# A change to a kernel

A Trainium2 kernel in Tile for eight cores. Each change is traced through the code before it is run; then its result is given, and at the end why.

## The inputs

From the reference program:

~~~python
kernel_name = 'mk_xattn_seq_d1_seqx_r4_61881b'
~~~

The reference program's inputs, by name, type and shape, before any split over the cores:

~~~text
x: bfloat16 [8, 512, 320]
ctx_2048: bfloat16 [8, 1601, 512]
fside_Bx4x4_0: bfloat16 [8, 4, 4]
L0_xattn_w_q: bfloat16 [320, 320]
L0_xattn_w_k: bfloat16 [512, 320]
L0_xattn_w_v: bfloat16 [512, 320]
L0_xattn_w_k_ip: bfloat16 [512, 320]
L0_xattn_w_v_ip: bfloat16 [512, 320]
L0_xattn_w_out: bfloat16 [320, 320]
L0_xattn_b_out: bfloat16 [320]
~~~

## The kernel

This version passes the check below.

~~~python
import numpy as np
import ml_dtypes
import concourse.bass as bass
import concourse.tile as tile
from concourse import mybir
from concourse.libnrt import get_dma_mask_from_physical, logical_to_physical_core_id
from concourse.libnrt import PhysicalAddress
BF = mybir.dt.bfloat16
F32 = mybir.dt.float32
ALU = mybir.AluOpType
ACTF = mybir.ActivationFunctionType
AX = mybir.AxisListType
H, DH, D, C = 20, 16, 320, 512
NQ, NK, NIP = 512, 1593, 8
NT = 12
KPAD = 1664
SHIFT = -20.0
LOW, HIGH = 1e-25, 1e30
TRI = [128, 128, 64]
STAGES = [[2 * k, 2 * k + 1] for k in range(6)]
REST = 6
def input_shard_spec():
    ax = ("core_a", "core_b", "hbm")
    return {
        "x": (ax, None, None),
        "ctx_2048": (ax, None, None),
        "fside_Bx4x4_0": (ax, None, None),
    }
def _constants():
    p = np.arange(128)
    c = np.zeros((128, 32), np.float32)
    c[:, 0:2] = ((p[:, None] % 32) // 16 == np.arange(2)).astype(np.float32)
    c[:, 4:12] = (p[:, None] // 16 == np.arange(8)).astype(np.float32)
    c[:, 12] = p % 32
    c[:, 13:17] = p[:, None] // 32 + 4 * np.arange(4)
    c[:, 17] = (p < 57).astype(np.float32)
    c[:, 18] = ((p >= 64) & (p < 121)).astype(np.float32)
    return c
def kernel(tc, ins, outs):
    nc = tc.nc
    x, ctx, bbox = ins["x"], ins["ctx_2048"], ins["fside_Bx4x4_0"]
    wq, wk, wv = ins["L0_xattn_w_q"], ins["L0_xattn_w_k"], ins["L0_xattn_w_v"]
    wki, wvi = ins["L0_xattn_w_k_ip"], ins["L0_xattn_w_v_ip"]
    wo, bo = ins["L0_xattn_w_out"], ins["L0_xattn_b_out"]
    out = outs[0]
    V, S, P, T = nc.vector, nc.scalar, nc.gpsimd, nc.tensor
    table = nc.inline_tensor(_constants(), name="consts_tab")
    eye = nc.inline_tensor(np.eye(128, dtype=ml_dtypes.bfloat16), name="eye_tab")
    from contextlib import ExitStack
    with ExitStack() as st:
        pool = st.enter_context(tc.tile_pool(name="keep", bufs=1))
        wpool = st.enter_context(tc.tile_pool(name="work", bufs=2))
        pst = ExitStack()
        ppool = pst.enter_context(tc.tile_pool(name="probs", bufs=29))
        ps_s = st.enter_context(tc.psum_pool(name="ps_s", bufs=2))
        ps_p = st.enter_context(tc.psum_pool(name="ps_p", bufs=2))
        every = [pool.tile([128, 8, D], BF, name=f"every{q}") for q in range(4)]
        res = [pool.tile([128, D], BF, name=f"res{q}") for q in range(4)]
        cst = pool.tile([128, 32], F32, name="cst")
        ident = pool.tile([128, 128], BF, name="ident")
        xs = pool.tile([128, 4, D], BF, name="xs")
        cxg = [ppool.tile([128, 3, C], BF, name="cx", tag="pr") for _ in range(5)]
        cx = lambda t: cxg[t // 3][:, t % 3, :]
        zero = pool.tile([128, 512], BF, name="zero")
        wq_s = pool.tile([128, 3, 384], BF, name="wq_s")
        wk_s = pool.tile([128, 4, 384], BF, name="wk_s")
        wv_s = pool.tile([128, 4, D], BF, name="wv_s")
        wki_s = pool.tile([128, 4, D], BF, name="wki_s")
        wvi_s = pool.tile([128, 4, D], BF, name="wvi_s")
        wo_s = pool.tile([128, 3, D], BF, name="wo_s")
        wo_p = pool.tile([128, 3, D], BF, name="wo_p")
        bo_s = pool.tile([128, D], BF, name="bo_s")
        bb_s = pool.tile([128, 16], BF, name="bb_s")
        def ctx_load(eng, a, b):
            eng.dma_start(out=cxg[a // 3][:, a % 3:a % 3 + b - a, :], in_=ctx[0, a * 128:b * 128, :].rearrange("(t p) c -> p t c", p=128))
        nc.sync.dma_start(out=xs[:, 0, :], in_=x[0, 0:128, :])
        nc.scalar.dma_start(out=ident[:], in_=eye[:, :])
        ctx_load(nc.scalar, 0, 2)
        nc.gpsimd.dma_start(out=cst[:], in_=table[:, :])
        nc.sync.dma_start(out=wq_s[:, 0:2, 0:D], in_=wq[0:256, :].rearrange("(t p) d -> p t d", p=128))
        nc.scalar.dma_start(out=wk_s[:, :, 0:D], in_=wk[:, :].rearrange("(t p) d -> p t d", p=128))
        nc.sync.dma_start(out=wq_s[0:64, 2, 0:D], in_=wq[256:320, :])
        ctx_load(nc.sync, 2, 3)
        ctx_load(nc.sync, 3, 6)
        ctx_load(nc.sync, 6, 9)
        ctx_load(nc.sync, 9, 12)
        nc.sync.dma_start(out=cxg[4][0:65, 0, :], in_=ctx[0, 1536:1601, :])
        nc.sync.dma_start(out=xs[:, 1:4, :], in_=x[0, 128:512, :].rearrange("(t p) d -> p t d", p=128))
        nc.sync.dma_start(out=wv_s[:], in_=wv[:, :].rearrange("(t p) d -> p t d", p=128))
        nc.sync.dma_start(out=wki_s[:], in_=wki[:, :].rearrange("(t p) d -> p t d", p=128))
        nc.sync.dma_start(out=wvi_s[:], in_=wvi[:, :].rearrange("(t p) d -> p t d", p=128))
        nc.sync.dma_start(out=wo_s[:, 0:2, :], in_=wo[0:256, :].rearrange("(t p) d -> p t d", p=128))
        nc.sync.dma_start(out=wo_s[0:64, 2, :], in_=wo[256:320, :])
        xT = pool.tile([128, 3, NQ], BF, name="xT")
        QT = pool.tile([128, 3, NQ], BF, name="QT")
        QM = [pool.tile([128, 3, 2, 128], BF, name=f"QM{q}") for q in range(4)]
        cxT = pool.tile([128, 4, KPAD], BF, name="cxT")
        cipT = pool.tile([128, 4, NIP], BF, name="cipT")
        KT = pool.tile([128, 3, KPAD], BF, name="KT")
        KP = pool.tile([128, 3, 128], BF, name="KP")
        VA = pool.tile([128, 13, H, 32], BF, name="VA")
        xb = pool.tile([128, 4, D], F32, name="xb")
        on2 = [pool.tile([128, 3, 4, 32], BF, name=f"on{k}") for k in range(2)]
        warm = pool.tile([128, 1], F32, name="warm")
        V.memset(zero[:], 0.0)
        V.memset(warm[:], 0.0)
        every_out = out.rearrange("b (t p) d -> p t b d", p=128)
        with tc.manual_schedule(engines={mybir.EngineType.PE, mybir.EngineType.Activation, mybir.EngineType.DVE}):
            S.activation(out=warm[:], in_=warm[:], func=ACTF.Exp)
            P.tensor_copy(out=wq_s[:, 0:2, 320:384], in_=wq_s[:, 0:2, 256:320])
            P.tensor_copy(out=wq_s[0:64, 2, 320:384], in_=wq_s[0:64, 2, 256:320])
            P.tensor_copy(out=wk_s[:, :, 320:384], in_=wk_s[:, :, 256:320])
            P.memset(cxT[:, :, 1593:1600], 0.0)
            P.memset(cxT[:, :, 1657:1664], 0.0)
            P.memset(KP[:], 0.0)
            for t in range(13):
                P.memset(VA[:, t, :, :], 1.0)
            P.memset(wo_p[:], 0.0)
            wo_v = wo.rearrange("(u hh d) n -> u hh d n", u=5, hh=4)
            for hh in range(4):
                for k in range(2):
                    P.dma_start(out=wo_p[32 * hh + 16 * k:32 * hh + 16 * k + 16, 0:3 - k, :], in_=wo_v[k::2, hh].rearrange("u d n -> d u n"))
            for k in range(2):
                P.memset(on2[k][:], 0.0)
            P.dma_start(out=bo_s[:], in_=bo.rearrange("(o d) -> o d", o=1).broadcast_to([128, D]))
            P.dma_start(out=bb_s[:], in_=bbox[0].rearrange("(o m) c -> o (m c)", o=1).broadcast_to([128, 16]))
            wt = ps_s.tile([128, 3, 512], F32, name="wt", tag="sc")[:, 0, :]
            def heat(n):
                for _ in range(n):
                    T.matmul(wt, lhsT=zero[:, 0:128], rhs=zero[:], start=True, stop=True)
            def x_T(t, n):
                pt = ps_p.tile([128, 3, 2, 128], BF, name="pt", tag="pp")
                for k in range(n):
                    for c in range(3):
                        T.transpose(pt[0:TRI[c], c, k, :], xs[:, t + k, c * 128:c * 128 + TRI[c]], ident[:])
                w = n * 128
                V.tensor_copy(out=xT[:, 0:2, t * 128:t * 128 + w], in_=pt[:, 0:2, 0:n, :].rearrange("p c k q -> p c (k q)"))
                V.tensor_copy(out=xT[0:64, 2, t * 128:t * 128 + w], in_=pt[0:64, 2, 0:n, :].rearrange("p k q -> p (k q)"))
            def ctx_T(t, early=False):
                pt = ps_p.tile([128, 2, 4, 128], BF, name="pt", tag="pp")
                if t == NT:
                    for c in range(4):
                        T.transpose(pt[:, 0, c, 0:65], cx(t)[0:65, c * 128:(c + 1) * 128], ident[0:65, 0:65])
                    V.tensor_copy(out=cxT[:, :, 1536:1593], in_=pt[:, 0, :, 0:57])
                    V.tensor_copy(out=cxT[:, :, 1600:1657], in_=pt[:, 0, :, 0:57])
                    V.tensor_copy(out=cipT[:], in_=pt[:, 0, :, 57:65])
                    return
                for k in range(2):
                    if early:
                        heat(1)
                    if early and k:
                        pt = ps_p.tile([128, 2, 4, 128], BF, name="pt", tag="pp")
                    for c in range(4):
                        T.transpose(pt[:, k, c, :], cx(t + k)[:, c * 128:(c + 1) * 128], ident[:])
                    if early and k == 0:
                        S.activation(out=cxT[:, :, t * 128:(t + 1) * 128], in_=pt[:, 0], func=ACTF.Copy)
                    elif early:
                        V.tensor_copy(out=cxT[:, :, (t + 1) * 128:(t + 2) * 128], in_=pt[:, 1])
                if not early:
                    V.tensor_copy(out=cxT[:, :, t * 128:(t + 2) * 128].rearrange("p c (t k) -> p t c k", t=2), in_=pt[:])
            def q_proj(g, lo, hi):
                n = hi - lo
                pq = ps_p.tile([128, 512], F32, name="pq", tag="pp")
                for c in range(3):
                    T.matmul(pq[:, 0:n], lhsT=wq_s[0:TRI[c], c, g * 128:(g + 1) * 128], rhs=xT[0:TRI[c], c, lo:hi], start=c == 0, stop=c == 2)
                V.tensor_copy(out=QT[:, g, lo:hi], in_=pq[:, 0:n])
                if lo == 0:
                    masks(0, g)
            def masks(qb, g):
                for hb in range(2):
                    V.tensor_scalar(out=QM[qb][:, g, hb, :], in0=QT[:, g, qb * 128:(qb + 1) * 128],
                                    scalar1=cst[:, hb:hb + 1], scalar2=None, op0=ALU.mult)
            def k_proj(s, g):
                lo, n = s * 256, 256 if s < REST else 128
                pk = ps_p.tile([128, 512], F32, name="pk", tag="pp")
                for c in range(4):
                    T.matmul(pk[:, 0:n], lhsT=wk_s[:, c, g * 128:(g + 1) * 128], rhs=cxT[:, c, lo:lo + n], start=c == 0, stop=c == 3)
                V.tensor_copy(out=KT[:, g, lo:lo + n], in_=pk[:, 0:n])
                if s == REST:
                    for r in range(4):
                        V.tensor_copy(out=KP[32 * r:32 * r + 32, g, 64 * (r % 2):64 * (r % 2) + 64], in_=pk[32 * r:32 * r + 32, 0:64])
            def v_proj(t):
                pv = ps_p.tile([128, D], F32, name="pv", tag="pp")
                for c in range(4):
                    T.matmul(pv[:], lhsT=cxT[:, c, t * 128:(t + 1) * 128], rhs=wv_s[:, c, :], start=c == 0, stop=c == 3)
                V.tensor_copy(out=VA[:, t, :, 0:16], in_=pv[:].rearrange("p (h d) -> p h d", h=H))
                if t == NT:
                    va = VA[:, t, :, :].rearrange("p (u k b) d -> p u k b d", k=2, b=2)
                    for k in range(2):
                        V.tensor_scalar(out=va[:, :, k, :, :], in0=va[:, :, k, :, :],
                                        scalar1=cst[:, 17 + k:18 + k], scalar2=None, op0=ALU.mult)
            def bank_list(qb):
                r = []
                for s in range(6):
                    for g in range(2):
                        for k in range(4):
                            r.append((qb, [(g, k, 2 * s), (g, k, 2 * s + 1)]))
                    if s % 2:
                        for k in range(4):
                            t = 2 * s - 2 + 2 * (k // 2)
                            r.append((qb, [(2, k, t), (2, k, t + 1)]))
                r += [(qb, [(0, 0, NT), (1, 0, NT)]), (qb, [(0, 2, NT), (1, 2, NT)]), (qb, [(2, 0, NT), (2, 0, NT)])]
                return r
            banks = []
            for qb in range(4):
                banks += bank_list(qb)
            chunks = []
            k = 0
            while k < len(banks):
                n = 3
                chunks.append(list(range(k, min(k + n, len(banks)))))
                k += n
            where = {}
            def s_mm(ci, ch):
                n = len(ch)
                ps = ps_s.tile([128, 3, 2, 256], F32, name="sc", tag="sc")
                pr = ppool.tile([128, 3, 4, 128], BF, name="pr", tag="pr")
                for j in range(2):
                    for i, b in enumerate(ch):
                        qb, sl = banks[b]
                        g, r, t = sl[j]
                        if t == NT:
                            rows = slice(32 * r, 32 * r + 64)
                            lhsT = KP[rows, g, :]
                        else:
                            rows = slice(32 * r, 32 * r + 32)
                            lhsT = KT[rows, g, t * 128:(t + 1) * 128]
                        T.matmul(ps[:, i, j, :], lhsT=lhsT, rhs=QM[qb][rows, g, :, :].rearrange("p h q -> p (h q)"), start=True, stop=True,
                                 tile_position=(rows.start, 0))
                S.activation(out=pr[:, 0:n, :, :].rearrange("p n h q -> p n (h q)"), in_=ps[:, 0:n, :, :].rearrange("p n j q -> p n (j q)"),
                             func=ACTF.Exp, bias=SHIFT, scale=0.25)
                for i, b in enumerate(ch):
                    where[b] = (pr, i, ci)
            acc = {}
            seen = set()
            def av(bs):
                for j in range(2):
                    todo = []
                    for b in bs:
                        qb, sl = banks[b]
                        pr, i, _ = where[b]
                        g, r, t = sl[j]
                        if t == NT and g == 2 and j:
                            continue
                        for rr in ((r, r + 1) if t == NT else (r,)):
                            for hb in range(2):
                                todo.append((8 * g + 2 * (rr % 2 if g == 2 else rr) + hb, t, pr[:, i, 2 * j + hb, :]))
                    for h, t, rhs in todo:
                        u, hh = h // 4, h % 4
                        if (qb, u == 4) not in acc:
                            acc[qb, u == 4] = ps_p.tile([128, 1 if u == 4 else 4, 128], F32, name="acc", tag="pp")
                        a, col = acc[qb, u == 4], u % 4
                        key = (qb, u == 4, hh)
                        T.matmul(a[32 * hh:32 * hh + 32, col, :], lhsT=VA[:, t, h, :], rhs=rhs,
                                 start=key not in seen, stop=True, skip_group_check=True, tile_position=(0, 32 * hh))
                        seen.add(key)
            PI = pool.tile([128, 2, NQ], BF, name="PI")
            VWo = pool.tile([128, 2, D], BF, name="VWo")
            bdk = pool.tile([128, 3, 8, NIP], BF, name="bdk")
            bdv = pool.tile([128, 3, 8, NIP], BF, name="bdv")
            sip = pool.tile([128, 4, H, NIP], F32, name="sip")
            mx = pool.tile([128, 4, H], F32, name="mx")
            pn = pool.tile([128, 4, H, NIP], BF, name="pn")
            mk = pool.tile([128, 4, 8], F32, name="mk")
            def ip_kv(w, bd):
                if True:
                    pk = ps_p.tile([128, 3, NIP], F32, name="pki", tag="pp")
                    for g in range(3):
                        for c in range(4):
                            T.matmul(pk[0:TRI[g], g, :], lhsT=w[:, c, g * 128:g * 128 + TRI[g]], rhs=cipT[:, c, :],
                                     start=c == 0, stop=c == 3)
                    for g in range(3):
                        n = TRI[g]
                        V.tensor_tensor(out=bd[0:n, g, :, :], in0=pk[0:n, g, :].unsqueeze(1).broadcast_to([n, 8, NIP]),
                                        in1=cst[0:n, 4:12].unsqueeze(2).broadcast_to([n, 8, NIP]), op=ALU.mult)
            def ip_mask():
                bx = wpool.tile([128, 4, 4], F32, name="bx")
                V.tensor_copy(out=bx[:], in_=bb_s[:].rearrange("p (m c) -> p m c", m=4))
                V.tensor_scalar(out=bx[:, :, 0:3:2], in0=bx[:, :, 0:3:2], scalar1=31.0, scalar2=None, op0=ALU.mult)
                V.tensor_scalar(out=bx[:, :, 1:4:2], in0=bx[:, :, 1:4:2], scalar1=15.0, scalar2=None, op0=ALU.mult)
                inx = wpool.tile([128, 4], F32, name="inx")
                tmp = wpool.tile([128, 4], F32, name="tmp4")
                V.tensor_scalar(out=inx[:], in0=bx[:, :, 0], scalar1=cst[:, 12:13], scalar2=None, op0=ALU.is_le)
                V.tensor_scalar(out=tmp[:], in0=bx[:, :, 2], scalar1=cst[:, 12:13], scalar2=None, op0=ALU.is_ge)
                V.tensor_tensor(out=inx[:], in0=inx[:], in1=tmp[:], op=ALU.mult)
                iny = wpool.tile([128, 4, 4], F32, name="iny")
                tm2 = wpool.tile([128, 4, 4], F32, name="tm2")
                yb = cst[:, 13:17].unsqueeze(2).broadcast_to([128, 4, 4])
                V.tensor_tensor(out=iny[:], in0=yb, in1=bx[:, :, 1].unsqueeze(1).broadcast_to([128, 4, 4]), op=ALU.is_ge)
                V.tensor_tensor(out=tm2[:], in0=yb, in1=bx[:, :, 3].unsqueeze(1).broadcast_to([128, 4, 4]), op=ALU.is_le)
                V.tensor_tensor(out=iny[:], in0=iny[:], in1=tm2[:], op=ALU.mult)
                V.tensor_tensor(out=iny[:], in0=iny[:], in1=inx[:].unsqueeze(1).broadcast_to([128, 4, 4]), op=ALU.mult)
                anyb = wpool.tile([128, 4], F32, name="anyb")
                V.tensor_reduce(out=anyb[:], in_=iny[:], axis=AX.X, op=ALU.max)
                V.tensor_scalar(out=mk[:, :, 0:4], in0=anyb[:].unsqueeze(2).broadcast_to([128, 4, 4]), scalar1=-10000.0, scalar2=None, op0=ALU.mult)
                V.tensor_scalar(out=mk[:, :, 4:8], in0=iny[:], scalar1=10000.0, scalar2=-10000.0, op0=ALU.mult, op1=ALU.add)
            def ip_score(qb):
                pi = ps_p.tile([128, H, NIP], F32, name="pi", tag="pp")
                for g in range(3):
                    n = TRI[g]
                    T.matmul(pi[:, 8 * g:8 * g + n // 16, :].rearrange("p h j -> p (h j)"), lhsT=QT[0:n, g, qb * 128:(qb + 1) * 128],
                             rhs=bdk[0:n, g, 0:n // 16, :].rearrange("p h j -> p (h j)"), start=True, stop=True)
                V.scalar_tensor_tensor(out=sip[:, qb, :, :], in0=pi[:], scalar=0.25,
                                       in1=mk[:, qb, :].unsqueeze(1).broadcast_to([128, H, NIP]), op0=ALU.mult, op1=ALU.add)
            def ip_max():
                V.tensor_reduce(out=mx[:], in_=sip[:], axis=AX.X, op=ALU.max)
                V.tensor_tensor(out=sip[:], in0=sip[:], in1=mx[:].unsqueeze(3).broadcast_to([128, 4, H, NIP]), op=ALU.subtract)
            def ip_exp():
                S.activation(out=sip[:], in_=sip[:], func=ACTF.Exp)
            def ip_norm():
                V.tensor_reduce(out=mx[:], in_=sip[:], axis=AX.X, op=ALU.add)
                V.reciprocal(out=mx[:], in_=mx[:])
                V.tensor_tensor(out=pn[:], in0=sip[:], in1=mx[:].unsqueeze(3).broadcast_to([128, 4, H, NIP]), op=ALU.mult)
            def ip_T(c, n):
                pt = ps_p.tile([128, 512], BF, name="pt", tag="pp")
                for qb in range(4):
                    T.transpose(pt[0:n, qb * 128:(qb + 1) * 128],
                                pn[:, qb, 16 * c:16 * c + n // 8, :].rearrange("p h j -> p (h j)"), ident[:])
                V.tensor_copy(out=PI[0:n, c, :], in_=pt[0:n, :])
            def ip_vwo(g):
                n = TRI[g]
                o, m = ((0, 64), (64, 64), (0, 32))[g]
                pw = ps_p.tile([128, D], F32, name="pw", tag="pp")
                T.matmul(pw[o:o + m, :], lhsT=bdv[0:n, g, 0:n // 16, :].rearrange("p h j -> p (h j)"), rhs=wo_s[0:n, g, :], start=True, stop=True)
                V.tensor_copy(out=VWo[o:o + m, g // 2, :], in_=pw[o:o + m, :])
            def xb_add():
                for t in range(4):
                    P.tensor_tensor(out=xb[:, t, :], in0=xs[:, t, :], in1=bo_s[:], op=ALU.add)
            oTs = {}
            us = {}
            lall = pool.tile([128, 4, 20], F32, name="lall")
            fmine = pool.tile([1, 16], F32, name="fmine")
            fall = pool.tile([1, 8, 16], F32, name="fall")
            fbad = pool.tile([1, 1], mybir.dt.int32, name="fbad")
            ones = pool.tile([128, 1], BF, name="ones")
            P.memset(ones[:], 1.0)
            P.memset(fmine[:], 1.0)
            pos = {}
            def fin_a(qb, last):
                if qb not in us:
                    us[qb] = wpool.tile([128, 5, 4, 32], F32, name="u")
                u = us[qb]
                lo, hi = (4, 5) if last else (0, 4)
                V.transpose(u[:, lo:hi, :, :].rearrange("p u a d -> p (u a d)"), acc[qb, last][:].rearrange("p u q -> p (u q)"))
                V.tensor_copy(out=lall[:, qb, lo * 4:hi * 4], in_=u[:, lo:hi, :, 16])
                rl = wpool.tile([128, 5, 4, 1], F32, name="rl")
                V.reciprocal(out=rl[:, lo:hi], in_=u[:, lo:hi, :, 16:17])
                on = on2[qb % 2]
                for k in range(1 if last else 2):
                    V.tensor_tensor(out=on[:, lo // 2:(hi + 1) // 2, :, 16 * k:16 * k + 16], in0=u[:, lo + k:hi:2, :, 0:16],
                                    in1=rl[:, lo + k:hi:2].broadcast_to([128, (hi - lo + 1) // 2, 4, 16]), op=ALU.mult)
                if qb not in oTs:
                    oTs[qb] = wpool.tile([128, 3, 128], BF, name="oT")
                lo, hi = (2, 3) if last else (0, 2)
                V.transpose(oTs[qb][:, lo:hi, :].rearrange("p u q -> p (u q)"), on[:, lo:hi].rearrange("p u a d -> p (u a d)"))
            def fin_ip(qb):
                po = pos[qb] = ps_p.tile([128, D], F32, name="po", tag="pp")
                qs = slice(qb * 128, (qb + 1) * 128)
                T.matmul(po[:], lhsT=PI[:, 0, qs], rhs=VWo[:, 0, :], start=True, stop=False)
                T.matmul(po[:], lhsT=PI[0:32, 1, qs], rhs=VWo[0:32, 1, :], start=False, stop=False)
            def fin_b(qb):
                fin_ip(qb)
                oT, po = oTs[qb], pos[qb]
                for u in range(3):
                    T.matmul(po[:], lhsT=oT[:, u, :], rhs=wo_p[:, u, :], start=False, stop=u == 2)
                V.tensor_tensor(out=res[qb][:], in0=po[:], in1=xb[:, qb, :], op=ALU.add)
            def check():
                cl = wpool.tile([128, 80], F32, name="cl")
                lf = lall[:].rearrange("p a h -> p (a h)")
                V.tensor_scalar(out=cl[:], in0=lf, scalar1=LOW, scalar2=HIGH, op0=ALU.max, op1=ALU.min)
                V.tensor_tensor(out=cl[:], in0=cl[:], in1=lf, op=ALU.is_equal)
                ok = wpool.tile([128, 1], F32, name="ok")
                V.tensor_reduce(out=ok[:], in_=cl[:], axis=AX.X, op=ALU.min)
                okb = wpool.tile([128, 1], BF, name="okb")
                V.tensor_copy(out=okb[:], in_=ok[:])
                pc = ps_p.tile([1, 1], F32, name="pc", tag="pp")
                T.matmul(pc[:], lhsT=okb[:], rhs=ones[:], start=True, stop=True)
                V.tensor_scalar(out=fmine[:, 0:1], in0=pc[:], scalar1=127.5, scalar2=None, op0=ALU.is_ge)
            cst_ = ExitStack()
            cc = cst_.enter_context(tc.collective(replica_groups=[list(range(8))], shared_outs=[e[:] for e in every] + [fall[:]], sems=5))
            def send(qb):
                ev = every[qb]
                recv = cc.sems[qb]
                for arm in tc.SwitchCoreId([mybir.EngineType.Pool, mybir.EngineType.SP], n=128):
                    r = arm.logical % 8
                    dst = logical_to_physical_core_id(arm.logical - r, 0, trn_type="TRN2")
                    pa = PhysicalAddress.from_phys(dst, node_id=0)
                    if r:
                        mask = get_dma_mask_from_physical(int(arm) % 128, dst)
                        cc.remote_dma(ev[:, r, :], res[qb][:], remote_sem=recv, pid=pa.pnc, routing_id=pa.rid, dma_engine_mask=mask)
                    else:
                        if qb == 0:
                            cc.wait_entry_barrier(synchronizes=[])
                        nsem = sum(get_dma_mask_from_physical(logical_to_physical_core_id(arm.logical + k, 0, trn_type="TRN2"),
                                                              int(arm) % 128).bit_count() for k in range(1, 8))
                        nc.sync.dma_start(out=every_out[:, qb, 0, :], in_=res[qb][:])
                        cc.wait_inc(recv, nsem, acquire=[ev[:]])
                        nc.sync.dma_start(out=every_out[:, qb, 1:8, :], in_=ev[:, 1:8, :])
            fill = []
            def F(name, cost, fn, *a):
                fill.append((name, cost, fn, a))
            def VF(ts):
                for t in ts:
                    F(f"v{t}", 656, v_proj, t)
            def KF(*ks):
                for s, g in ks:
                    F(f"k{s}{g}", 264 if s == REST else 526, k_proj, s, g)
            def CF(*ts):
                for t in ts:
                    F(f"c{t}", 528 if t < NT else 264, ctx_T, t)
            KF((0, 1))
            CF(2)
            KF((1, 0), (1, 1))
            CF(4)
            F("q2", 200, q_proj, 2, 0, 128)
            KF((0, 2), (1, 2), (2, 0))
            CF(6)
            KF((2, 1), (3, 0))
            CF(8)
            KF((3, 1), (2, 2), (3, 2), (4, 0))
            CF(10)
            KF((4, 1), (5, 0))
            CF(12)
            KF((5, 1), (4, 2), (5, 2))
            F("x1", 400, x_T, 1, 2)
            KF((6, 0))
            F("x3", 200, x_T, 3, 1)
            KF((6, 1), (6, 2))
            for g in range(3):
                F(f"q{g}r", 590, q_proj, g, 128, 512)
            for g in range(3):
                F(f"m1{g}", 0, masks, 1, g)
            VF(range(6))
            F("ipm", 0, ip_mask)
            F("xb", 0, xb_add)
            VF(range(6, 13))
            F("ipk", 700, ip_kv, wki_s, bdk)
            F("ipv", 700, ip_kv, wvi_s, bdv)
            for qb in range(4):
                F(f"ips{qb}", 700, ip_score, qb)
            F("ipx", 0, ip_max)
            for qb in range(2, 4):
                for g in range(3):
                    F(f"m{qb}{g}", 0, masks, qb, g)
            fill = fill[::-1]
            done = set()
            def pop():
                name, cost, fn, a = fill.pop()
                fn(*a)
                done.add(name)
                return cost
            heat(5)
            x_T(0, 1)
            ctx_T(0, True)
            q_proj(0, 0, 128)
            k_proj(0, 0)
            q_proj(1, 0, 128)
            def needs(b):
                qb, sl = banks[b]
                r = set()
                for g, _, t in sl:
                    s = t // 2
                    if (s, g) != (0, 0):
                        r.add(f"k{s}{g}")
                    if qb:
                        r.add(f"m{qb}{g}")
                    elif g == 2:
                        r.add("q2")
                return r
            later = []
            groups = []
            for qb in range(4):
                own = [b for b in range(len(banks)) if banks[b][0] == qb]
                g2 = [b for b in own if banks[b][1][0][0] == 2]
                main = own if qb == 3 else [b for b in own if b not in g2]
                for lst, last in ((main, False), (g2, True)):
                    if last and qb == 3:
                        continue
                    part = [lst[k:k + 2] for k in range(0, len(lst), 2)]
                    for k, p in enumerate(part):
                        groups.append((p, qb, last, k == len(part) - 1))
            nch = len(chunks)
            LAG = 70
            ip_end = 0
            ngrp = 0
            cur = 0
            budget = 0
            out_done = set()
            used = 0
            def av_ok():
                if ngrp >= len(groups):
                    return False
                g, qb, _, _ = groups[ngrp]
                if qb == 3 and any(banks[b][1][0][0] == 2 for b in g) and 2 not in out_done:
                    return False
                return all(b in where and where[b][2] <= cur - 2 for b in g) and all(f"v{t}" in done for b in g for _, _, t in banks[b][1])
            def fin_send(qb):
                fin_b(qb)
                send(qb)
                out_done.add(qb)
            while cur < nch or ngrp < len(groups) or later:
                if cur < nch:
                    ch = chunks[cur]
                    s_mm(cur, ch)
                budget = min(budget, 0) + 850
                for b in [b for c in chunks[cur + 1:cur + (3 if cur > 1 else 2)] for b in c]:
                    while not needs(b) <= done:
                        budget -= pop()
                for item in [l for l in later if l[0] <= cur]:
                    later.remove(item)
                    item[1](*item[2])
                    budget -= 300
                lag = len(where) - used
                burst = not fill or lag > LAG
                tasks = 0
                while budget > 0:
                    if burst and av_ok():
                        g, qb, last, end = groups[ngrp]
                        av(g)
                        budget -= 140
                        lag -= len(g)
                        used += len(g)
                        ngrp += 1
                        if end:
                            fin_a(qb, last)
                            if qb == 3:
                                fin_a(qb, True)
                            if last or qb == 3:
                                t0 = max(cur + 3, ip_end)
                                later.append((t0, fin_send, (qb,)))
                    elif fill and not (tasks and acc):
                        budget -= pop()
                        tasks += fill == [] or fill[-1][1] > 0
                        if not fill:
                            later.append((cur + 3, ip_exp, ()))
                            later.append((cur + 5, ip_norm, ()))
                            later.append((cur + 8, ip_T, (0, 128)))
                            later.append((cur + 9, ip_T, (1, 32)))
                            for g in range(3):
                                later.append((cur + 4 + g, ip_vwo, (g,)))
                            ip_end = cur + 11
                    else:
                        break
                cur += 1
            check()
        cc.remote_dma_broadcast_einops(fall[:], fmine[:], remote_sem=cc.sems[4], repeat="R p f -> S p R f")
        cc.wait_inc(cc.sems[4], 16, acquire=[fall[:]])
        cst_.close()
        fmin = wpool.tile([1, 1], F32, name="fmin")
        V.tensor_reduce(out=fmin[:], in_=fall[:].rearrange("p r f -> p (r f)"), axis=AX.X, op=ALU.min)
        V.tensor_scalar(out=fbad[:], in0=fmin[:], scalar1=0.5, scalar2=None, op0=ALU.is_lt)
        bad = nc.values_load(fbad[0:1, 0:1], min_val=0, max_val=1, skip_runtime_bounds_check_because="a comparison gives 0 or 1")
        pst.close()
        with tc.If(bad > 0, preferred_fallthrough_block=False), ExitStack() as sst:
            fpool = sst.enter_context(tc.tile_pool(name="slow", bufs=2))
            rall = fpool.tile([128, 4, D], BF, name="rall")
            with tc.For_i(0, 4, 1) as qi:
                qst = fpool.tile([128, 3, 128], BF, name="qst")
                V.tensor_copy(out=qst[:], in_=QT[:, :, bass.ds(qi * 128, 128)])
                pist = fpool.tile([128, 2, 128], BF, name="pist")
                V.tensor_copy(out=pist[:, 0, :], in_=PI[:, 0, bass.ds(qi * 128, 128)])
                V.tensor_copy(out=pist[0:32, 1, :], in_=PI[0:32, 1, bass.ds(qi * 128, 128)])
                onq = fpool.tile([128, H, DH], BF, name="onq")
                for h in range(H):
                    g, k = h // 8, h % 8
                    off = 64 * ((k // 2) % 2)
                    qm = fpool.tile([128, 128], BF, name="qm")
                    V.tensor_scalar(out=qm[:], in0=qst[:, g, :], scalar1=cst[:, 4 + k:5 + k], scalar2=None, op0=ALU.mult)
                    sa = ps_s.tile([128, 3, 512], F32, name="sa", tag="sc")
                    for j in range(3):
                        T.matmul(sa[:, j, :], lhsT=qm[:], rhs=KT[:, g, j * 512:(j + 1) * 512], start=True, stop=True)
                    sb = ps_s.tile([128, 3, 512], F32, name="sb", tag="sc")
                    T.matmul(sb[:, 0, 0:57], lhsT=qm[:], rhs=KT[:, g, 1536:1593], start=True, stop=True)
                    m2 = fpool.tile([128, 2], F32, name="m2")
                    V.tensor_reduce(out=m2[:, 0:1], in_=sa[:].rearrange("p a k -> p (a k)"), axis=AX.X, op=ALU.max)
                    V.tensor_reduce(out=m2[:, 1:2], in_=sb[:, 0, 0:57], axis=AX.X, op=ALU.max)
                    mb = fpool.tile([128, 1], F32, name="mb")
                    V.tensor_reduce(out=mb[:], in_=m2[:], axis=AX.X, op=ALU.max)
                    V.tensor_scalar(out=mb[:], in0=mb[:], scalar1=-0.25, scalar2=None, op0=ALU.mult)
                    pa = fpool.tile([128, 12, 128], BF, name="pa")
                    pb = fpool.tile([128, 128], BF, name="pb")
                    V.memset(pb[:], 0.0)
                    S.activation(out=pa[:].rearrange("p a k -> p (a k)"), in_=sa[:].rearrange("p a k -> p (a k)"), func=ACTF.Exp, bias=mb[:], scale=0.25)
                    S.activation(out=pb[:, off:off + 57], in_=sb[:, 0, 0:57], func=ACTF.Exp, bias=mb[:], scale=0.25)
                    pT = fpool.tile([128, 12, 128], BF, name="pT")
                    pT2 = fpool.tile([128, 128], BF, name="pT2")
                    for lo, hi in ((0, 6), (6, 13)):
                        tp = ps_p.tile([128, 7, 128], BF, name="tp", tag="pp")
                        for t in range(lo, hi):
                            T.transpose(tp[:, t - lo, :], pa[:, t, :] if t < NT else pb[:], ident[:])
                        V.tensor_copy(out=pT[:, lo:min(hi, NT), :], in_=tp[:, 0:min(hi, NT) - lo, :])
                        if hi > NT:
                            V.tensor_copy(out=pT2[:], in_=tp[:, NT - lo, :])
                    oa = ps_p.tile([128, 32], F32, name="oa", tag="pp")
                    for t in range(13):
                        T.matmul(oa[:], lhsT=pT[:, t, :] if t < NT else pT2[:], rhs=VA[:, t, h, :], start=t == 0, stop=t == NT)
                    r1 = fpool.tile([128, 1], F32, name="r1")
                    V.reciprocal(out=r1[:], in_=oa[:, 16:17])
                    V.tensor_scalar(out=onq[:, h, :], in0=oa[:, 0:16], scalar1=r1[:], scalar2=None, op0=ALU.mult)
                tp = ps_p.tile([128, 3, 128], BF, name="tp2", tag="pp")
                onf = onq[:].rearrange("p h d -> p (h d)")
                for c in range(3):
                    T.transpose(tp[0:TRI[c], c, :], onf[:, c * 128:c * 128 + TRI[c]], ident[:])
                oq = fpool.tile([128, 3, 128], BF, name="oq")
                V.tensor_copy(out=oq[:, 0:2, :], in_=tp[:, 0:2, :])
                V.tensor_copy(out=oq[0:64, 2, :], in_=tp[0:64, 2, :])
                po = ps_p.tile([128, D], F32, name="pq2", tag="pp")
                T.matmul(po[:], lhsT=pist[:, 0, :], rhs=VWo[:, 0, :], start=True, stop=False)
                T.matmul(po[:], lhsT=pist[0:32, 1, :], rhs=VWo[0:32, 1, :], start=False, stop=False)
                for c in range(3):
                    n = TRI[c]
                    T.matmul(po[:], lhsT=oq[0:n, c, :], rhs=wo_s[0:n, c, :], start=False, stop=c == 2)
                V.tensor_tensor(out=rall[:, bass.ds(qi, 1), :].rearrange("p a d -> p (a d)"), in0=po[:],
                                in1=xb[:, bass.ds(qi, 1), :].rearrange("p a d -> p (a d)"), op=ALU.add)
            with tc.collective(replica_groups=[list(range(8))], shared_outs=[e[:] for e in every], sems=1) as c2:
                for qb in range(4):
                    c2.remote_dma_broadcast_einops(every[qb][:], rall[:, qb, :], remote_sem=c2.sems[0], repeat="R p f -> S p R f")
                c2.wait_inc(c2.sems[0], 64, acquire=[e[:] for e in every])
            for qb in range(4):
                nc.sync.dma_start(out=every_out[:, qb, :, :], in_=every[qb][:])
~~~

## The check

Each version is built for the chip and then run in the instruction-level simulator with its race detector on. The run must end, and the outputs must be finite and agree with the reference within bounds. A version can fail by a data race, a semaphore race, a deadlock, NaN or inf, wrong values, a read of memory that it has not written, or a refusal by the build. The simulator fills memory that was never written with NaN and refuses most reads of bytes that still belong to an earlier tile. Tile gives a tile its slot at its first write; tiles of one tag take their slots in the order in which the code first writes them, while other ready work may be reordered; a deadlock over slots is found when the kernel is built.

## Change 1, to the kernel above

~~~diff
--- before.py
+++ after.py
@@ -195,11 +195,16 @@
                     for g in range(2):
                         for k in range(4):
                             r.append((qb, [(g, k, 2 * s), (g, k, 2 * s + 1)]))
-                    if s % 2:
+                    if s % 2 and qb < 3:
                         for k in range(4):
                             t = 2 * s - 2 + 2 * (k // 2)
                             r.append((qb, [(2, k, t), (2, k, t + 1)]))
-                r += [(qb, [(0, 0, NT), (1, 0, NT)]), (qb, [(0, 2, NT), (1, 2, NT)]), (qb, [(2, 0, NT), (2, 0, NT)])]
+                r += [(qb, [(0, 0, NT), (1, 0, NT)]), (qb, [(0, 2, NT), (1, 2, NT)])]
+                if qb == 3:
+                    for t in (0, 4, 8):
+                        for k in range(4):
+                            r.append((qb, [(2, k, t + 2 * (k // 2)), (2, k, t + 2 * (k // 2) + 1)]))
+                r.append((qb, [(2, 0, NT), (2, 0, NT)]))
                 return r
             banks = []
             for qb in range(4):
@@ -364,18 +369,30 @@
                 for u in range(3):
                     T.matmul(po[:], lhsT=oT[:, u, :], rhs=wo_p[:, u, :], start=False, stop=u == 2)
                 V.tensor_tensor(out=res[qb][:], in0=po[:], in1=xb[:, qb, :], op=ALU.add)
-            def check():
-                cl = wpool.tile([128, 80], F32, name="cl")
-                lf = lall[:].rearrange("p a h -> p (a h)")
-                V.tensor_scalar(out=cl[:], in0=lf, scalar1=LOW, scalar2=HIGH, op0=ALU.max, op1=ALU.min)
-                V.tensor_tensor(out=cl[:], in0=cl[:], in1=lf, op=ALU.is_equal)
-                ok = wpool.tile([128, 1], F32, name="ok")
-                V.tensor_reduce(out=ok[:], in_=cl[:], axis=AX.X, op=ALU.min)
+            oks = [pool.tile([128, 1], F32, name=f"ok{k}") for k in range(2)]
+            def check(src, k):
+                n = src.shape[1]
+                cl = wpool.tile([128, 76], F32, name="cl")
+                V.tensor_scalar(out=cl[:, 0:n], in0=src, scalar1=LOW, scalar2=HIGH, op0=ALU.max, op1=ALU.min)
+                V.tensor_tensor(out=cl[:, 0:n], in0=cl[:, 0:n], in1=src, op=ALU.is_equal)
+                V.tensor_reduce(out=oks[k][:], in_=cl[:, 0:n], axis=AX.X, op=ALU.min)
+            lflat = lall[:].rearrange("p a h -> p (a h)")
+            def fin_early():
+                fin_ip(3)
+                for u in range(2):
+                    T.matmul(pos[3][:], lhsT=oTs[3][:, u, :], rhs=wo_p[:, u, :], start=False, stop=False)
+                check(lflat[:, 0:76], 0)
+            def fin_last():
+                fin_a(3, True)
+                T.matmul(pos[3][:], lhsT=oTs[3][:, 2, :], rhs=wo_p[:, 2, :], start=False, stop=True)
+                check(lflat[:, 76:80], 1)
                 okb = wpool.tile([128, 1], BF, name="okb")
-                V.tensor_copy(out=okb[:], in_=ok[:])
+                V.tensor_tensor(out=okb[:], in0=oks[0][:], in1=oks[1][:], op=ALU.mult)
+                V.tensor_tensor(out=res[3][:], in0=pos[3][:], in1=xb[:, 3, :], op=ALU.add)
                 pc = ps_p.tile([1, 1], F32, name="pc", tag="pp")
                 T.matmul(pc[:], lhsT=okb[:], rhs=ones[:], start=True, stop=True)
                 V.tensor_scalar(out=fmine[:, 0:1], in0=pc[:], scalar1=127.5, scalar2=None, op0=ALU.is_ge)
+                send(3)
             cst_ = ExitStack()
             cc = cst_.enter_context(tc.collective(replica_groups=[list(range(8))], shared_outs=[e[:] for e in every] + [fall[:]], sems=5))
             def send(qb):
@@ -422,22 +439,23 @@
             KF((4, 1), (5, 0))
             CF(12)
             KF((5, 1), (4, 2), (5, 2))
-            F("x1", 400, x_T, 1, 2)
-            KF((6, 0))
-            F("x3", 200, x_T, 3, 1)
-            KF((6, 1), (6, 2))
+            F("x1", 200, x_T, 1, 1)
+            KF((6, 0), (6, 1), (6, 2))
             for g in range(3):
-                F(f"q{g}r", 590, q_proj, g, 128, 512)
+                F(f"q{g}r", 200, q_proj, g, 128, 256)
             for g in range(3):
                 F(f"m1{g}", 0, masks, 1, g)
             VF(range(6))
             F("ipm", 0, ip_mask)
             F("xb", 0, xb_add)
             VF(range(6, 13))
-            F("ipk", 700, ip_kv, wki_s, bdk)
-            F("ipv", 700, ip_kv, wvi_s, bdv)
+            F("x2", 400, x_T, 2, 2)
+            for g in range(3):
+                F(f"q{g}s", 400, q_proj, g, 256, 512)
+            F("ipk", 250, ip_kv, wki_s, bdk)
+            F("ipv", 250, ip_kv, wvi_s, bdv)
             for qb in range(4):
-                F(f"ips{qb}", 700, ip_score, qb)
+                F(f"ips{qb}", 250, ip_score, qb)
             F("ipx", 0, ip_max)
             for qb in range(2, 4):
                 for g in range(3):
@@ -472,10 +490,8 @@
             for qb in range(4):
                 own = [b for b in range(len(banks)) if banks[b][0] == qb]
                 g2 = [b for b in own if banks[b][1][0][0] == 2]
-                main = own if qb == 3 else [b for b in own if b not in g2]
+                main = [b for b in own if b not in g2]
                 for lst, last in ((main, False), (g2, True)):
-                    if last and qb == 3:
-                        continue
                     part = [lst[k:k + 2] for k in range(0, len(lst), 2)]
                     for k, p in enumerate(part):
                         groups.append((p, qb, last, k == len(part) - 1))
@@ -491,8 +507,6 @@
                 if ngrp >= len(groups):
                     return False
                 g, qb, _, _ = groups[ngrp]
-                if qb == 3 and any(banks[b][1][0][0] == 2 for b in g) and 2 not in out_done:
-                    return False
                 return all(b in where and where[b][2] <= cur - 2 for b in g) and all(f"v{t}" in done for b in g for _, _, t in banks[b][1])
             def fin_send(qb):
                 fin_b(qb)
@@ -511,26 +525,30 @@
                     item[1](*item[2])
                     budget -= 300
                 lag = len(where) - used
+                thin = lambda: fill and fill[-1][1] <= 250 and acc
                 burst = not fill or lag > LAG
                 tasks = 0
                 while budget > 0:
-                    if burst and av_ok():
+                    if av_ok() and (burst or (tasks and lag > 12 and was_thin)) and not (thin() and not tasks):
                         g, qb, last, end = groups[ngrp]
                         av(g)
                         budget -= 140
                         lag -= len(g)
                         used += len(g)
                         ngrp += 1
-                        if end:
+                        if end and qb == 3 and last:
+                            fin_last()
+                        elif end:
                             fin_a(qb, last)
                             if qb == 3:
-                                fin_a(qb, True)
-                            if last or qb == 3:
+                                later.append((cur + 3, fin_early, ()))
+                            if last:
                                 t0 = max(cur + 3, ip_end)
                                 later.append((t0, fin_send, (qb,)))
                     elif fill and not (tasks and acc):
+                        was_thin = bool(thin())
+                        tasks += fill[-1][1] > 0
                         budget -= pop()
-                        tasks += fill == [] or fill[-1][1] > 0
                         if not fill:
                             later.append((cur + 3, ip_exp, ()))
                             later.append((cur + 5, ip_norm, ()))
@@ -542,7 +560,6 @@
                     else:
                         break
                 cur += 1
-            check()
         cc.remote_dma_broadcast_einops(fall[:], fmine[:], remote_sem=cc.sems[4], repeat="R p f -> S p R f")
         cc.wait_inc(cc.sems[4], 16, acquire=[fall[:]])
         cst_.close()
~~~

### Trace

1. The diff, in order.
 - `bank_list`: for `qb == 3` the twelve g=2 banks move behind the main banks. `banks` and `chunks` change order; the count does not.
 - `check(src, k)`, `oks`, `fin_early`, `fin_last`: the qb 3 ending is split. Touches `lall`, `cl` [128,76], `oks`, `okb`, `pos[3]`, `res[3]`, `pc` (tag "pp", 2 slots) and `send(3)`.
 - Fill list: x_T and q_proj are split into 128..256 and 256..512; ipk, ipv and ips cost 250 instead of 700.
 - Groups: qb 3 now has a main list and a g2 list like the others.
 - `av_ok`: the guard for qb 3 is dropped.
 - Main loop: `thin`, `was_thin`, av work after a thin task, and new end-of-list branches.
 - The trailing `check()` is removed.

2. Bank order. Each qb has 48 + 12 + 3 = 63 banks, so 252 banks and 84 chunks of three. For qb 3 the main banks are 189..238 (50, exactly 25 groups) and the g2 banks are 239..251 (13, 7 groups). All six t pairs of g=2 appear: t = 0, 4, 8 plus `2 * (k // 2)`. No bank is lost.

3. Can `fin_last` run before `fin_early`, so that `pos[3]` is missing? Bank 238 is in chunk 79, so the last main group is ready at cur 81 (`where[b][2] <= cur - 2`). With fill long empty, av keeps up: about 6 groups per trip against 3 banks arriving. `fin_early` is then due at 84. Bank 251 is in chunk 83, ready at cur 85. `fin_early` comes first. Closed.

4. PSUM slots of tag "pp" at the end. `acc[3, True]` takes one slot and `pos[3]` the other at cur 84. `fin_last` reads acc by `V.transpose`, then finishes and reads `pos[3]`; `pc` comes third and can take acc's slot. DVE makes `okb` before it needs `pc`, so no cycle forms. `pos[3]` is a separate tile from acc, so acc's start matmuls do not clear its written-bits: the Trainium skill's PSUM page limits a first matmul's clearing to one bank.

5. The split check. `lflat[:, 0:76]` covers qb 0..2 (60 columns) and qb 3 columns 0..15, written by `fin_a(3, False)`; 76:80 is written by `fin_a(3, True)`. `cl[:, 0:n]` fits 76. The multiply of `oks` reads two tiles that have both been written. `was_thin` is read only when `tasks` is nonzero, hence after a pop has set it. These places are sound.

6. Split projections. `masks(1, g)` needs QT columns 128..256, written by q{g}r; masks for qb 2 and 3 come after q{g}s in the list. `ip_score(qb)` also follows q{g}s. Closed by list order.

7. The new av pacing. Question: does `t0 = max(cur + 3, ip_end)` still protect `fin_send`? `ip_end` starts at 0 and becomes `cur + 11` only where `if not fill:` fires. Any qb that ends before fill is empty gets `cur + 3` alone. The schedule has to be run.

8. Fill before av starts. Each trip brings budget 850 and negative leftovers carry over, so the cumulative popped cost follows 850 per trip. Cumulative costs: k52 12046, x1 12246, k62 13038, q2r 13638, then v0 14294 and on by 656. After cur 15 the total is 13638, after cur 16 it is 14950 (v1), after cur 19 17574 (v5). At cur 22 the target is 19550: v8 gives 19542, so v9 also goes, 20198. Budget is left at -648. Forced pops through `needs` never run far ahead of this: at cur 4 the total is 4412 (k20), a target of 4250.

9. av by hand, qb 0 having 25 main groups + 7 g2 groups = 32.
 - cur 23: lag 72 > 70, budget 202, 2 groups. Lag 68.
 - cur 24: lag 71, budget 772, 6 groups (8 in all). Lag 59.
 - cur 25, 26, 27: lags 62, 65, 68; v10, v11, v12, one each, since `tasks and acc` stops further pops.
 - cur 28: lag 71, 7 groups (15). Lag 57.
 - cur 29..32: x2, q0s, q1s, q2s, cost 400, not thin. Lag reaches 69.
 - cur 33: lag 72; ipk is thin, so it pops first, leaving 600: 5 groups (20).
 - cur 34: budget 750; ipv, then 500: 4 groups (24).
 - cur 35: budget 790; ips0, then 540: 4 groups (28). The main list ended at the 25th, calling `fin_a(0, False)`.
 - cur 36: budget 830; ips1, then 580: 5 groups (33). The 32nd is the g2 end of qb 0: `fin_a(0, True)` and `later.append((t0, fin_send, (qb,)))`.
 Lag stays far above 12 throughout, all v are done, and bank 62 sits in chunk 20, so `av_ok` holds.

10. State at cur 36: fill still holds ips2, ips3, ipx and six masks, so `ip_end` is 0 and `t0` = 39. Cur 37 pops ips2, cur 38 pops ips3; after ips3 `tasks` is 1, so the zero-cost entries remain. At cur 39 the `later` list is handled before the budget loop, and `needs` for chunks 40 and 41 (banks up to 125, qb 1) forces nothing. `fin_send(0)` runs now.

11. What it reads: `fin_b(0)` calls `fin_ip(0)`: `T.matmul(po[:], lhsT=PI[:, 0, qs], rhs=VWo[:, 0, :], ...)`. The only writers are `V.tensor_copy(out=PI[0:n, c, :], ...)` in `ip_T` and the copy to `VWo` in `ip_vwo`. Both are queued only once fill is empty, cur 39 or later, for +8, +9 and +4..+6. Does another line write them earlier? No memset of `PI` or `VWo` exists. Both tiles are therefore read ahead of their first write in the traced program, and the order is fixed by Python, not by scheduling. A slack of one or two trips in the hand count would not help: `PI` comes at least eight trips after fill ends.

12. Does the older pacing share this? There ips cost 700 and av ran only on bursts: about 5 groups at cur 23, 7 at 26, and two more bursts, near 26 groups before fill ends around cur 39. That is below 32, so `ip_end` was set in time. The new thin rule adds 4 or 5 groups per trip and breaks this margin.

13. Probs slots: just after the cur 28 chunk is issued about 25 chunks are live, against 29 slots, so no slot deadlock is met earlier. The tail (steps 3 to 5) holds. The certain fault is the read of `PI` and `VWo` in `fin_send(0)` before anything has written them; a refusal by the build would be another face of the same read. The forecast is a read of unwritten memory.

Verdict before the run: it reads memory that it has not written, or goes out of bounds (chance of passing: 4 in 100).

### Result

The version read memory that it had not written, or went out of bounds.

~~~text
concourse.bass_interp.WorkerFailure: Worker process crashed during simulation: 1 (exit code 1), 2 (exit code 1), 3 (exit code 1), 4 (exit code 1), 5 (exit code 1), 6 (exit code 1), 7 (exit code 1), 8 (exit code 1)
Worker 1 raised RuntimeError: Attempt to read data for sbuf tensor PI_206 (id: 47) accessed memory that's uninitialized
(The other workers' errors are in this exception's `raised`, and on stderr.)
~~~

## Trying a fix

Steps 9 to 11 found this: the message's `PI_206` is `PI`, read by `fin_ip(0)` at cur 39 while `ip_end` is still 0. A repair must hold every queued `fin_send` until `ip_end` is set and reached; testing at dispatch keeps the new pacing.

~~~diff
--- before.py
+++ after.py
@@ -521,5 +521,5 @@
                     while not needs(b) <= done:
                         budget -= pop()
-                for item in [l for l in later if l[0] <= cur]:
+                for item in [l for l in later if l[0] <= cur and (l[1] is not fin_send or 0 < ip_end <= cur)]:
                     later.remove(item)
                     item[1](*item[2])
~~~

Fill empties at cur 39, so `ip_end` is 50; `ip_vwo` runs at 43 to 45 and `ip_T` at 47 and 48. Both `fin_send(0)` and `fin_send(1)` then run at 50. The new risk is the two slots of `oT`: both stay held until 50, but `fin_a(2, False)` needs bank 187, in chunk 62, hence cur 64. A fault in the tail, hidden by the first, remains possible but looks unlikely. Chance of passing: 87 in 100.

The patched version passed the check.

The run confirms that the fault is gone and no second one shows; the patched version was not run on a chip. The patch cures it: the first `fin_send` moves from cur 39 to 50, behind its writers, and no part of the change is given up. The run does not test the hold alone at other pacings. `fin_early` also calls `fin_ip` without the hold; only its late place, cur 84, protects it, so it merits the same condition, with `fin_last` kept behind it, since `fin_last` uses `pos[3]`.

## Why change 1 failed

The rule is write before read in program order. It comes from the code and the message: Tile orders a read behind the writes that the Python loop has already issued, and here no write to `PI` or `VWo` has been issued yet.

The passing kernel had the same `t0` line and was protected by pacing alone: 26 groups when `fill` emptied at cur 38, giving `ip_end` 49 before the 32nd group. A chip would also be harmed, multiplying leftover bytes into the output (not run).

The trace in hindsight. The forecast was right. Steps 9 and 10 decided it: the recount gives the same 2, 6, 7, 5, 4, 4 and 5 groups, and `fill` empties only later in the trip of cur 39. Step 12's count near 26 groups holds, with the old `fill` ending at cur 38. The patched version keeps the split check, the split projections and the qb 3 reordering, so the closures of steps 2 to 6 hold in the check. Step 13's aside about a build refusal was a guess; the simulator reported the read.

To carry over. When a change alters the pacing of a Python-built schedule, rerun it by hand and check that each deferred reader is still emitted after its deferred writers, especially where a start value such as `ip_end = 0` stands for "not yet known".
